# Mixed network: gating, MLP, recurrence, causal attention, routing and experts

A Trainium2 kernel in raw Bass, and a series of changes to it. Each change is traced through the code, then its result is given.

The kernel runs its layers as successive phases over 32 images of 1,025 tokens, with `H` and `XN` held in SBUF for the whole kernel and each phase taking its own tensors and its own semaphores, the latter cleared and returned by `P.clear`. Inside a phase each engine that takes part runs its own program in an `nc.Block`, mostly a loop over image pairs, and counting semaphores order producers against consumers. In attention, the tensor, scalar and vector engines walk the same step list (`MAIN` or `TAIL`) for each image: "s" scores, "m", "j" and "t" prepare the next image's row maxima, "w" weighs values, and "d", "r" and "o" divide and project. Two PSUM tensors `ps` alternate over the "s", "t" and "o" steps, three `Q`/`K` buffers rotate over images, and the sync engine loads image x + 1 while earlier ones are computed. Preset increments stand in for the steps that the first image does not have.

## The inputs

The reference program's inputs, by name, type and shape:

~~~text
x: float32 [32, 1, 224, 224]
cls_tok: float32 [1, 1, 64]
L0_tok_W: float32 [64, 49]
L0_tok_b: float32 [64]
L0_tok_pos: float32 [1, 1024, 64]
L0_attn_wq: float32 [64, 64]
L0_attn_wk: float32 [64, 64]
L0_attn_wv: float32 [64, 64]
L0_attn_wa: float32 [64, 128]
L0_attn_wg: float32 [64, 64]
L0_attn_wo: float32 [64, 64]
L0_attn_gn_weight: float32 [64]
L0_attn_gn_bias: float32 [64]
L0_attn_bias: float32 [64]
L0_ffn_attention_mask: float32 [8, 1, 1, 1024]
L0_ffn_wr: float32 [64, 1]
L0_ffn_br: float32 [1]
L0_ffn_w1: float32 [64, 256]
L0_ffn_b1: float32 [256]
L0_ffn_w2: float32 [256, 64]
L0_ffn_b2: float32 [64]
L1_attn_W_ih: float32 [64, 64]
L1_attn_W_hh: float32 [64, 64]
L1_attn_b_ih: float32 [64]
L1_attn_b_hh: float32 [64]
L1_ffn_ln1_w: float32 [64]
L1_ffn_ln2_w: float32 [64]
L1_ffn_wq: float32 [64, 64]
L1_ffn_wk: float32 [32, 64]
L1_ffn_wv: float32 [32, 64]
L1_ffn_wo: float32 [64, 64]
L1_ffn_router_w: float32 [8, 64]
L1_ffn_w1: float32 [8, 170, 64]
L1_ffn_w2: float32 [8, 64, 170]
L1_ffn_w3: float32 [8, 170, 64]
~~~

## The kernel

This version passes the check below. Parts that the changes do not touch are left out, as marked.

~~~python
import numpy as np
import concourse.bass as bass
from concourse import mybir
from contextlib import ExitStack
F32 = mybir.dt.float32
BF16 = mybir.dt.bfloat16
ALU = mybir.AluOpType
ACT = mybir.ActivationFunctionType
AX = mybir.AxisListType
B = 32
D = 64
T = 1025
CH = 257
HP = 2 * CH
TP = 2 * HP
PD = 49
KSEL = 511
NH, NKV, HD = 4, 2, 16
TB, NTB = 114, 9
SB, NSB = 128, 8
TC, NTC = 342, 3
TQ = TC * NTC
NE, HID = 8, 170
NTL = -(-NE * HID // 128)
RB = 103
NEG = -1.0e30
LOWEST = -3.4028234663852886e38
HUGE = 3.0e38
TERMS = [(0, 0), (0, 1), (1, 0), (1, 1), (0, 2), (2, 0)]
NT = len(TERMS)
class Place:
# ... lines 32 to 35 left out
    def sb(self, ctx, name, shape, dt=F32):
        return ctx.enter_context(self.nc.sbuf_tensor(name, shape, dt))
    def ps(self, ctx, name, shape, dt=F32):
        return ctx.enter_context(self.nc.psum_tensor(name, shape, dt))
    def sem(self, name):
        self.used.append(self.sems.enter_context(self.nc.semaphore(name)))
        return self.used[-1]
# ... lines 43 to 46 left out
            def _(sp):
                for s in used:
                    sp.sem_clear(s)
        self.sems.close()
def wait_alone(eng, sem, value, passed):
    eng.wait_ge(sem, value)
    eng.sem_inc(passed, 1)
def mm2(nc, out, lhsT, rhs, start=True, stop=True):
    for c in range(2):
        last = nc.tensor.matmul(out[:, c, 0:CH], lhsT, rhs[:, c, :], start=start, stop=stop)
    return last
# ... lines 58 to 66 left out
def load_phase(nc, P, dmas, name):
    ready = P.sem(f"{name}_consts")
    with nc.Block() as block:
        @block.sync
        def _(sp):
            for dst, src in dmas:
                sp.dma_start(dst, src).then_inc(ready, 16)
            sp.wait_ge(ready, 16 * len(dmas))
# ... lines 75 to 88 left out
            def _(sp):
                with sp.Fori(0, B // 2) as j:
                    for k in range(2):
                        i = 2 * j + k
                        sp.wait_ge(patch_free, i + 1)
                        sp.dma_start(patch[k][:], patches[:, i, :, :]).then_inc(patch_ready[k], 16)
            @block.tensor
            def _(pe):
                pe.sem_inc(patch_free, 2)
                with pe.Fori(0, B // 2) as j:
                    for k in range(2):
                        i = 2 * j + k
                        pe.wait_ge(patch_ready[k], 16 * j + 16)
                        pe.wait_ge(emb_free, i + 1)
                        last = mm2(nc, emb[k], wtok[:], patch[k])
                        last.then_inc(emb_ready, 1)
                        pe.wait_ge(emb_ready, i + 1)
                        pe.sem_inc(patch_free, 1)
# ... lines 107 to 117 left out
                        dve.wait_ge(emb_ready, i + 1)
                        nc.vector.tensor_tensor(H[:, i, :, :], emb[k][:, :, 0:CH], pos2,
                                                ALU.add).then_inc(emb_free, 1)
def norm_phase(nc, P, name, cst, src, dst, eps, centre, spill=None):
    with ExitStack() as c:
        sq = [P.sb(c, f"{name}_sq{k}", [128, 2, CH]) for k in range(2)]
        lg = [P.sb(c, f"{name}_lg{k}", [128, 2, CH]) for k in range(2)]
        rs = [P.sb(c, f"{name}_rs{k}", [128, 2, CH]) for k in range(2)]
        cen = [P.ps(c, f"{name}_cen{k}", [128, 2, 512]) for k in range(2)]
        var = [P.ps(c, f"{name}_var{k}", [128, 2, 512]) for k in range(2)]
        centred, squared, var_ready = (P.sem(f"{name}_{x}") for x in ("centred", "squared", "var_ready"))
        var_read, rstd_ready, normed = (P.sem(f"{name}_{x}") for x in ("var_read", "rstd_ready", "normed"))
        spilled = P.sem(f"{name}_spilled")
        with nc.Block() as block:
            if spill is not None:
                @block.sync
                def _(sp):
                    sp.dma_start(spill, src[:].rearrange("p b c n -> p (b c n)")).then_inc(spilled, 16)
                    sp.wait_ge(spilled, 16)
            @block.tensor
            def _(pe):
                with pe.Fori(0, B // 2) as j:
                    if centre:
                        for k in range(2):
                            i = 2 * j + k
# ... lines 143 to 150 left out
            def _(act):
                act.preload_act_table_set("natural_log_exp_and_others")
                act.sem_inc(var_read, 2)
                with act.Fori(0, B // 2) as j:
                    for k in range(2):
                        i = 2 * j + k
                        if centre:
                            act.wait_ge(centred, i + 1)
                            nc.scalar.activation(sq[k][:], cen[k][:, :, 0:CH], ACT.Square).then_inc(squared, 1)
                        else:
                            nc.scalar.activation(sq[k][:], src[:, i, :, :], ACT.Square).then_inc(squared, 1)
                    for k in range(2):
# ... lines 163 to 171 left out
            def _(dve):
                dve.sem_inc(normed, 2)
                with dve.Fori(0, B // 2) as j:
                    for k in range(2):
                        i = 2 * j + k
                        dve.wait_ge(rstd_ready, i + 1)
                        left = cen[k][:, :, 0:CH] if centre else src[:, i, :, :]
                        nc.vector.tensor_tensor(dst[:, i, :, :], left, rs[k][:], ALU.mult).then_inc(normed, 1)
# ... lines 180 to 191 left out
            def _(pe):
                pe.wait_ge(wo_scaled, 1)
                with pe.Fori(0, B // 2) as j:
                    for k in range(2):
                        i = 2 * j + k
                        pe.wait_ge(y_added, i + 1)
                        mm2(nc, g[k], wg[:], XN[:, i, :, :]).then_inc(g_ready, 1)
                    for k in range(2):
                        i = 2 * j + k
                        pe.wait_ge(silu_ready, i + 1)
                        mm2(nc, y[k], wo[:], sl[k]).then_inc(y_ready, 1)
            @block.scalar
            def _(act):
                act.preload_act_table_set("silu_and_others")
                with act.Fori(0, B // 2) as j:
                    for k in range(2):
                        i = 2 * j + k
                        act.wait_ge(g_ready, i + 1)
                        nc.scalar.activation(sl[k][:], g[k][:, :, 0:CH], ACT.Silu).then_inc(silu_ready, 1)
            @block.vector
            def _(dve):
                nc.vector.tensor_scalar(wo[:], wo[:], gnb[:, 0:1], None, ALU.mult).then_inc(wo_scaled, 1)
                dve.sem_inc(y_added, 2)
                with dve.Fori(0, B // 2) as j:
                    for k in range(2):
                        i = 2 * j + k
                        dve.wait_ge(y_ready, i + 1)
                        nc.vector.scalar_tensor_tensor(H[:, i, :, :], y[k][:, :, 0:CH], ab[:, 0:1], H[:, i, :, :],
                                                       ALU.add, ALU.add).then_inc(y_added, 1)
# ... lines 221 to 230 left out
            def _(pe):
                with pe.Fori(0, B // 2) as j:
                    for k in range(2):
                        i = 2 * j + k
                        pe.wait_ge(w_copied, i + 1)
                        mm2(nc, w[k], wr[:], XN[:, i, :, :]).then_inc(w_ready, 1)
            @block.scalar
            def _(act):
                act.sem_inc(w_copied, 2)
                for k in range(2):
                    act.sem_inc(stored[k], 32)
                with act.Fori(0, B // 2) as j:
                    for k in range(2):
                        i = 2 * j + k
                        act.wait_ge(w_ready, i + 1)
                        act.wait_ge(stored[k], 32 * j + 32)
                        nc.scalar.activation(row[k][:], w[k][:, :, 0:CH], ACT.Identity,
                                             bias=br[:, 0:1]).then_inc(w_copied, 1)
            @block.sync
            def _(sp):
                with sp.Fori(0, B // 2) as j:
                    for k in range(2):
                        i = 2 * j + k
                        sp.wait_ge(w_copied, i + 3)
                        for h in range(2):
                            sp.dma_start(wr_rows[bass.ds(i, 1), h, :],
                                         row[k][64 * h:64 * h + 1, :, :].rearrange("p c n -> p (c n)"))\
                                .then_inc(stored[k], 16)
                for k in range(2):
                    sp.wait_ge(stored[k], 32 * (B // 2) + 32)
def top_phase(nc, P, wr_rows, sel_rows):
    with ExitStack() as c:
# ... lines 263 to 267 left out
        with nc.Block() as block:
            @block.sync
            def _(sp):
                sp.dma_start(w[:], wr_rows.rearrange("b h n -> b (h n)")).then_inc(loaded, 16)
                sp.wait_ge(step, 2 + 128 + 3)
                sp.dma_start(sel_rows.rearrange("b h n -> b (h n)"), w[:]).then_inc(stored, 16)
                sp.wait_ge(stored, 16)
            @block.vector
            def _(dve):
# ... lines 277 to 287 left out
                nc.vector.tensor_tensor(w[:, 0:T], left[:, 0:T], w[:, 0:T], ALU.mult).then_inc(step, 1)
                nc.vector.memset(w[:, T:TP], 0.0).then_inc(step, 1)
def mlp_phase(nc, P, A, H, XN, sel_rows):
    with ExitStack() as c:
# ... lines 292 to 304 left out
            def _(sp):
                with sp.Fori(0, B // 2) as j:
                    for k in range(2):
                        i = 2 * j + k
                        sp.wait_ge(y_read, i + 1)
                        for h in range(2):
                            sp.dma_start(sel[k][64 * h:64 * h + 64, :, :].rearrange("p c n -> p (c n)"),
                                         sel_rows[bass.ds(i, 1), h, :].broadcast_to([64, HP]))\
                                .then_inc(sel_ready[k], 16)
# ... lines 314 to 329 left out
            def _(act):
                act.preload_act_table_set("gelu_apprx_tanh_and_others")
                act.sem_inc(gelu_ready, 2)
                with act.Fori(0, B // 2) as j:
                    for k in range(2):
                        i = 2 * j + k
                        for m in range(4):
                            act.wait_ge(u_ready, 4 * i + m + 1)
                            nc.scalar.activation(act_out[k][:, m, :, :], u[m % 2][:, :, 0:CH], ACT.Gelu_apprx_tanh,
                                                 bias=b1[:, m:m + 1]).then_inc(gelu_ready, 1)
            @block.gpsimd
            def _(pool):
                with pool.Fori(0, B // 2) as j:
                    for k in range(2):
                        i = 2 * j + k
                        nc.gpsimd.tensor_tensor(H[:, i, :, :], H[:, i, :, :], XN[:, i, :, :], op=ALU.add)\
                            .then_inc(r_ready, 1)
# ... lines 347 to 375 left out
            def _(pe):
                with pe.Fori(0, B // 2) as j:
                    for k in range(2):
                        i = 2 * j + k
                        for q in range(2):
                            nc.tensor.matmul(z[k][:, q, 0:CH], wih[:], XN[:, i, q, :], start=True, stop=False)
                        for q in range(2):
                            pe.wait_ge(tanh_done[q], i + 1)
                            nc.tensor.matmul(z[k][:, q, 0:CH], whh[:], hid[1 - k][:, q, :], start=False, stop=True)\
                                .then_inc(z_ready[q], 1)
# ... lines 386 to 409 left out
def qkv_phase(nc, P, A, HN, cst, parts_d, va_d):
    NQK = (NH + NKV) * HD
    with ExitStack() as c:
# ... lines 413 to 433 left out
        with nc.Block() as block:
            @block.vector
            def _(dve):
                nc.vector.tensor_scalar(wq[:], wq[:], ln1[:, 0:1], None, ALU.mult).then_inc(w_scaled, 1)
                for k in range(2):
                    nc.vector.memset(va[k][:, :, :, HD:32], 1.0).then_inc(ones_set, 1)
                    nc.vector.memset(va[k][:, NTB - 1, :, 0:HD], 0.0).then_inc(ones_set, 1)
                dve.wait_ge(ones_set, 4)
                dve.sem_inc(cos_done, 2)
# ... lines 443 to 479 left out
            def _(pe):
                pe.wait_ge(w_scaled, 1)
                with pe.Fori(0, B // 2) as j:
                    for k in range(2):
                        i = 2 * j + k
                        for h in range(2):
# ... lines 486 to 488 left out
                            for q in range(2):
                                pe.wait_ge(sin_done, 4 * i + 2 * h + q + 1)
                                nc.tensor.matmul(turned[q][0:NQK, 0:CH], wq[:, h, 1, 0:NQK], HN[:, i, q, :],
                                                 start=True, stop=True).then_inc(turned_ready, 1)
                        pe.wait_ge(v_copied, 2 * i + 4)
                        wait_alone(pe, va_done, i + 1, passed)
# ... lines 495 to 518 left out
            def _(pool):
                pool.sem_inc(d1_done, 2)
                pool.sem_inc(p3_done, 2)
                with pool.Fori(0, B // 2) as j:
                    for k in range(2):
                        i = 2 * j + k
                        pool.wait_ge(p1_done, i + 1)
                        pool.wait_ge(p3_done, i + 1)
                        nc.gpsimd.tensor_tensor(r1[k][:], qc[k][:], part[k][:, 0, :], op=ALU.subtract)\
                            .then_inc(d1_done, 1)
            @block.sync
            def _(sp):
                for k in range(2):
                    sp.sem_inc(stored[k], 64)
                with sp.Fori(0, B // 2) as j:
                    for k in range(2):
# ... lines 535 to 538 left out
                        for m, done in enumerate((p1_done, p2_done, p3_done)):
                            sp.wait_ge(done, i + (3 if m == 2 else 1))
                            sp.dma_start(parts_d[bass.ds(i, 1), m, :, :].rearrange("a p n -> (a p) n"),
                                         part[k][:, m, :]).then_inc(stored[k], 16)
                for k in range(2):
                    sp.wait_ge(stored[k], 64 * (B // 2) + 64)
def load_stacks(sp, parts_d, i, Q, K, arrived):
    for n, (a, b) in enumerate(TERMS):
        sp.dma_start(Q[HD * n:HD * n + HD, :, :],
                     parts_d[bass.ds(i, 1), a, 0:NH * HD, :].rearrange("z (h d) t -> d (z h) t", d=HD))\
            .then_inc(arrived, 16)
        sp.dma_start(K[HD * n:HD * n + HD, :, :],
                     parts_d[bass.ds(i, 1), b, NH * HD:(NH + NKV) * HD, :].rearrange("z (h d) t -> d (z h) t", d=HD))\
            .then_inc(arrived, 16)
def attention_phase(nc, P, A, XN, H, parts_d, va_d, cst):
    NR = HD * NT + 2
    NMX = 2 * NH * NTB
    with ExitStack() as c:
        Q = [P.sb(c, f"aq{k}", [NR, NH, TP], BF16) for k in range(3)]
        K = [P.sb(c, f"ak{k}", [NR, NKV, TP], BF16) for k in range(3)]
        mask1, mask2 = P.sb(c, "mask1", [TB, TB], BF16), P.sb(c, "mask2", [128, 128], BF16)
        mask1f, mask2f = P.sb(c, "mask1f", [TB, TB]), P.sb(c, "mask2f", [128, 128])
        wo, sel = P.sb(c, "attn_wo", [128, D]), P.sb(c, "attn_sel", [128, 128])
        mx = P.sb(c, "mx", [TB, NTB, NH])
        m2 = P.sb(c, "mx2", [TB, 4, NH, 2])
        m3 = P.sb(c, "mx3", [TB, NH * 3])
        nm = P.sb(c, "nm", [TB, 2, NH, NTB])
        nmh = P.sb(c, "nmh", [TB, NH, NTB], BF16)
        nmT = [P.sb(c, f"nmT{k}", [NMX, TB], BF16) for k in range(2)]
        free = H[:].rearrange("p b c n -> p (b c n)")
        at = [0]
        def carve(n):
            at[0] += n
            return free[:, at[0] - n:at[0]]
        V = [carve(NTB * NH * 32).rearrange("p (b n) -> p b n", b=NTB) for _ in range(2)]
        prob = [carve(NH * TC).rearrange("p (h n) -> p h n", h=NH) for _ in range(3)]
        yv, rec, yn, lden = ([carve(TC) for _ in range(2)] for _ in range(4))
        ps = [P.ps(c, f"att_ps{n}", [128, 2, 512]) for n in range(2)]
        mp = [P.ps(c, f"att_mp{n}", [128, 512]) for n in range(2)]
        av = [P.ps(c, f"att_av{n}", [128, 512]) for n in range(2)]
        load_phase(nc, P, [(mask1f[:], A["mask1"]), (mask2f[:], A["mask2"]), (wo[:], A["attn_wo"]),
                           (sel[:], A["attn_sel"])], "att")
        set_up = P.sem("att_set_up")
        with nc.Block() as block:
            @block.vector
            def _(dve):
                for k in range(3):
                    nc.vector.memset(K[k][HD * NT:NR, :, :], 1.0).then_inc(set_up, 1)
                nc.vector.tensor_copy(mask1[:], mask1f[:]).then_inc(set_up, 1)
                nc.vector.tensor_copy(mask2[:], mask2f[:]).then_inc(set_up, 1)
        stacks_in = [P.sem(f"att_stacks_in{k}") for k in range(3)]
        rest_in = [P.sem(f"att_rest_in{k}") for k in range(2)]
        scored, expd, summed = P.sem("att_scored"), P.sem("att_exp"), P.sem("att_summed")
        mscored, reduced, joined = P.sem("att_mscored"), P.sem("att_reduced"), P.sem("att_joined")
        hi, lo, turned, nm_copied = (P.sem(f"att_{x}") for x in ("hi", "lo", "turned", "nm_copied"))
        y_copied, den_ready, rec_done, y_normed = (P.sem(f"att_{x}") for x in ("y_copied", "den_ready", "rec_done", "y_normed"))
        ln_done, rec_ready, newton = (P.sem(f"att_{x}") for x in ("ln_done", "rec_ready", "newton"))
        o_ready, o_added, passed = P.sem("att_o_ready"), P.sem("att_o_added"), P.sem("att_passed")
        units = []
        for t in range(NTB):
            n = 1 if t < 4 else 2 if t < 8 else 3
            w = TB * (t + 1) // n
            units += [(t, h, z, w * z, w) for h in range(NH) for z in range(n)]
        NU = len(units)
        pieces = [(q, s, max(SB * s, TC * q)) for q in range(NTC) for s in range(NSB + 1) if SB * s < TC * (q + 1)]
        NPC = len(pieces)
        NEX = 2 * NPC
        ends = [max(p for p in range(NPC) if pieces[p][0] == q) for q in range(NTC)]
        S_IN, R_IN = 16 * 2 * NT, 16 * (2 * NH + 1)
        FIRST_M, LAST_M = 1, NEX - 11
        def steps(last):
            out, m = [], 0
            for p in range(NPC):
                for u in (2 * p, 2 * p + 1):
                    out.append(("s", u))
                    while not last and m < NU and u >= FIRST_M + m * (LAST_M - FIRST_M) // NU:
                        out.append(("m", m))
                        m += 1
                    if not last and u == LAST_M:
                        out.append(("j", 0))
                    if not last and u == LAST_M + 2:
                        out.append(("t", 0))
                out.append(("w", p - 1))
                for q in range(NTC):
                    if p == ends[q - 1] + 2 if q else p == 1:
                        out.append(("d", q - 1))
                    if p == ends[q - 1] + 3 if q else p == 2:
                        out.append(("r", q - 1))
                    if p == ends[q - 1] + 4 if q else p == 3:
                        out.append(("o", q - 1))
            if last:
                out += [("w", NPC - 1), ("d", NTC - 1), ("r", NTC - 1), ("o", NTC - 1)]
            return out
        MAIN, TAIL = steps(False), steps(True)
        slots = {id(x): [e for e in x if e[0] in "sto"] for x in (MAIN, TAIL)}
        assert len(slots[id(MAIN)]) % 2 == 0 and NU % 2 == 0
        def keys(s):
            return SB if s < NSB else 1
        def every_image(run, before):
            before()
            run(0, 0, 0, 0, 0, MAIN, True)
            with run.eng.Fori(0, (B - 2) // 6) as j:
                for z in range(1, 7):
                    run(6 * j + z, z % 2, 3 * j + z // 2, z % 3, 2 * j + z // 3, MAIN, False)
            run(B - 1, (B - 1) % 2, (B - 1) // 2, (B - 1) % 3, (B - 1) // 3, TAIL, False)
        with nc.Block() as block:
            @block.sync
            def _(sp):
                def load(x, g):
                    load_stacks(sp, parts_d, x, Q[g], K[g], stacks_in[g])
                def rows(x, b, g):
                    sp.dma_start(V[b].rearrange("p b n -> p (b n)"),
                                 va_d[bass.ds(x, 1), :, :].rearrange("a p n -> (a p) n")).then_inc(rest_in[b], 16)
                    sp.wait_ge(nm_copied, x + 1)
                    for a in range(2):
                        for h in range(NH):
                            r = NTB * (NH * a + h)
                            sp.dma_start(Q[g][HD * NT + a:HD * NT + a + 1, h, 0:TB * NTB].rearrange("p (t n) -> p t n", n=TB),
                                         nmT[b][r:r + NTB, :]).then_inc(rest_in[b], 16)
                load(0, 0)
                load(1, 1)
                rows(0, 0, 0)
                load(2, 2)
                rows(1, 1, 1)
                def next_image(x, z, more):
                    sp.wait_ge(summed, NPC * (x - 1) + 3)
                    if more:
                        load(x + 1, z % 3)
                    rows(x, z % 2, (z + 2) % 3)
                with sp.Fori(0, (B - 2) // 6 - 1) as j:
                    for z in range(6):
                        next_image(6 * j + z + 2, z, True)
                for z in range(6):
                    next_image(B - 6 + z, z, z < 5)
            @block.tensor
            def _(pe):
                def top_unit(n, x, g, wait):
                    t, h, z, s, w = units[n]
                    slot = mp[n % 2]
                    if wait:
                        pe.wait_ge(reduced, NU * x + n - 1)
                    edge = s + w == TB * (t + 1)
                    last = nc.tensor.matmul(slot[0:TB, 0:w], Q[g][0:HD * NT, h, TB * t:TB * t + TB],
                                            K[g][0:HD * NT, h // 2, s:s + w], start=True, stop=not edge)
                    if edge:
                        last = nc.tensor.matmul(slot[0:TB, w - TB:w], cst["ident16"][0:TB, 0:TB],
                                                mask1[:], start=False, stop=True)
                    last.then_inc(mscored, 1)
                def turn(slot, x):
# ... lines 688 to 690 left out
                def before():
                    pe.wait_ge(stacks_in[0], S_IN)
                    for n in range(NU):
                        top_unit(n, 0, 0, n >= 2)
                    turn(ps[1], 0)
                def image(i, b, half, g, third, order, first):
                    mine = slots[id(order)]
                    def slot_free(n):
                        kind, what = mine[n - 2] if n >= 2 else slots[id(MAIN)][n - 2]
                        img = i if n >= 2 else i - 1
                        if kind == "s":
                            pe.wait_ge(expd, NEX * (img + 1) + what + 1)
                        elif kind == "o":
                            pe.wait_ge(o_added, NTC * (img + 1) + what + 1)
                        else:
                            pe.wait_ge(nm_copied, img + 2)
                    def score(slot, u):
                        q, s, t0 = pieces[u // 2]
                        kv, w, m = u % 2, TC * (q + 1) - t0, keys(s)
                        for z in range(2):
# ... lines 711 to 714 left out
                            if edge:
                                last = nc.tensor.matmul(slot[0:m, z, 0:e - a], cst["ident16"], mask2[:, a:e],
                                                        start=False, stop=True)
                        last.then_inc(scored, 1)
                    def weigh(p):
                        v = V[b] if p >= 0 else V[1 - b]
                        q, s, t0 = pieces[p]
                        x = (NTC * b + (q if p >= 0 else -1)) % 2
                        w, m = TC * (q + 1) - t0, keys(s)
                        if s == 0:
                            pe.wait_ge(rec_done, NTC * i + q + 1)
                        wait_alone(pe, expd, NEX * (i + 1) + 2 * p + 2, passed)
                        for h in range(NH):
                            last = nc.tensor.matmul(av[x][32 * h:32 * h + 32, t0 - TC * q:TC],
                                                    v[0:m, s, 32 * h:32 * h + 32],
                                                    prob[p % 3][0:m, h, 0:w], start=(s == 0), stop=(p % NPC in ends))
                        last.then_inc(summed, 1)
                    def denominators(q):
                        x = (NTC * b + q) % 2
                        pe.wait_ge(y_copied, NTC * i + q + 1)
                        nc.tensor.matmul(av[x][:, 0:TC], sel[:], yv[x], start=True, stop=True).then_inc(den_ready, 1)
                    def project(slot, q):
                        x, t0 = (NTC * b + q) % 2, TC * (q % NTC)
                        pe.wait_ge(y_normed, NTC * i + q + 3)
                        for hf in range(2):
                            a, e = max(t0, HP * hf), min(t0 + TC, HP * hf + HP)
                            if a < e:
                                last = nc.tensor.matmul(slot[64 * hf:64 * hf + 64, 0, a - t0:e - t0],
                                                        wo[:], yn[x][:, a - t0:e - t0], start=True, stop=True)
                        last.then_inc(o_ready, 1)
                    pe.wait_ge(stacks_in[g], S_IN * third + S_IN)
                    pe.wait_ge(rest_in[b], R_IN * half + R_IN)
                    n = 0
                    for kind, what in order:
                        if first and kind in "wdro" and what < 0:
                            n += kind == "o"
                            continue
                        if kind in "sto":
                            slot_free(n)
                            slot = ps[n % 2]
                            n += 1
                        if kind == "s":
                            score(slot, what)
                        elif kind == "m":
                            if what == 0:
                                pe.wait_ge(stacks_in[(g + 1) % 3], S_IN * (third + (g == 2)) + S_IN)
                            top_unit(what, i + 1, (g + 1) % 3, True)
                        elif kind == "t":
                            turn(slot, i + 1)
                        elif kind == "w":
                            weigh(what)
                        elif kind == "d":
                            denominators(what)
                        elif kind == "o":
                            project(slot, what)
                image.eng = pe
                every_image(image, before)
            @block.scalar
            def _(act):
                act.preload_act_table_set("natural_log_exp_and_others")
                def image(i, b, half, g, third, order, first):
                    n = 0
                    for kind, u in order:
                        if kind == "d" and not (first and u < 0):
                            x = (NTC * b + u) % 2
                            act.wait_ge(den_ready, NTC * i + u + 1)
                            nc.scalar.activation(lden[x], av[x][:, 0:TC], ACT.Ln).then_inc(ln_done, 1)
                            act.wait_ge(ln_done, NTC * i + u + 1)
                            act.wait_ge(y_normed, NTC * i + u + 1)
                            nc.scalar.activation(rec[x], lden[x], ACT.Exp, scale=-1.0).then_inc(rec_ready, 1)
                        if kind == "s":
                            q, s, t0 = pieces[u // 2]
                            kv, w, m = u % 2, TC * (q + 1) - t0, keys(s)
                            act.wait_ge(scored, NEX * i + u + 1)
                            if kv == 0:
                                act.wait_ge(summed, NPC * i + u // 2 + 1)
                            nc.scalar.activation(prob[(u // 2) % 3][0:m, 2 * kv:2 * kv + 2, 0:w],
                                                 ps[n % 2][0:m, :, 0:w], ACT.Exp, scale=0.25).then_inc(expd, 1)
                        n += kind in "sto"
                image.eng = act
                every_image(image, lambda: act.sem_inc(expd, NEX))
            @block.vector
            def _(dve):
                def reduce(n, x):
                    t, h, z, s, w = units[n]
                    dve.wait_ge(mscored, NU * x + n + 1)
                    if t < 4:
                        out = mx[:, t, h:h + 1]
# ... lines 803 to 807 left out
                def join(x):
                    dve.wait_ge(reduced, NU * x + NU)
                    nc.vector.tensor_reduce(mx[:, 4:8, :], m2[:], axis=AX.X, op=ALU.max).then_inc(joined, 1)
                    nc.vector.tensor_reduce(mx[:, 8, :], m3[:].rearrange("p (h c) -> p h c", c=3),
# ... lines 812 to 822 left out
                def before():
                    dve.sem_inc(summed, 3)
                    dve.sem_inc(rec_done, 2)
                    dve.sem_inc(y_normed, 2)
                    dve.sem_inc(o_added, NTC)
                    for n in range(NU):
                        reduce(n, 0)
                    join(0)
                    copy_turned(ps[1], 0, 0)
                def image(i, b, half, g, third, order, first):
                    n = 0
                    for kind, what in order:
                        slot = ps[n % 2]
                        n += kind in "sto"
                        if first and kind in "wdro" and what < 0:
                            continue
                        if kind == "m":
                            reduce(what, i + 1)
                        elif kind == "j":
                            join(i + 1)
                        elif kind == "t":
                            copy_turned(slot, i + 1, 1 - b)
                        elif kind == "w" and what % NPC in ends:
                            q = pieces[what][0] if what >= 0 else -1
                            x = (NTC * b + q) % 2
                            dve.wait_ge(summed, NPC * i + what + 1 + 3)
                            dve.wait_ge(y_normed, NTC * i + q + 1)
                            nc.vector.tensor_copy(yv[x], av[x][:, 0:TC]).then_inc(y_copied, 1)
                        elif kind == "r":
                            x = (NTC * b + what) % 2
                            dve.wait_ge(rec_ready, NTC * i + what + 1)
                            nc.vector.tensor_tensor(lden[x], rec[x], av[x][:, 0:TC], ALU.mult).then_inc(rec_done, 1)
                            dve.wait_ge(rec_done, NTC * i + what + 3)
                            nc.vector.scalar_tensor_tensor(rec[x], lden[x], -2.0, rec[x], ALU.add, ALU.mult)\
                                .then_inc(newton, 1)
                            dve.wait_ge(newton, NTC * i + what + 1)
                            nc.vector.scalar_tensor_tensor(yn[x], rec[x], -1.0, yv[x], ALU.mult, ALU.mult)\
                                .then_inc(y_normed, 1)
                        elif kind == "o":
                            dve.wait_ge(o_ready, NTC * i + what + 1)
                            img, t0 = (i if what >= 0 else i - 1), TC * (what % NTC)
                            flatx = XN[:, img, :, :].rearrange("p c n -> p (c n)")
                            for hf in range(2):
                                a, e = max(t0, HP * hf), min(t0 + TC, HP * hf + HP)
                                if a < e:
                                    r, cs = slice(64 * hf, 64 * hf + 64), slice(a - HP * hf, e - HP * hf)
# ... lines 869 to 872 left out
                every_image(image, before)
                dve.wait_ge(o_added, NTC * B + NTC)
def router_phase(nc, P, A, FL, cst, we_d):
    E2 = 2 * NE
    NB_ = 5
    with ExitStack() as c:
        rw, ln2 = P.sb(c, "rw", [128, E2]), P.sb(c, "ln2r", [128, 1])
        lg = [P.sb(c, f"lg{k}", [E2, NB_ * RB]) for k in range(2)]
        LT = P.sb(c, "LT", [RB, B, NB_ * E2])
# ... lines 882 to 919 left out
                def _(act):
                    with act.Fori(0, B // 2) as j:
                        for k in range(2):
                            i = 2 * j + k
                            act.wait_ge(turned, i + 1)
                            nc.scalar.activation(LT[:, i, :], tp[k][:, 0:NB_ * E2], ACT.Copy).then_inc(lt_copied, 1)
        NG = B * NB_ * 2
# ... lines 927 to 935 left out
            def wide(x):
                return x[:].broadcast_to([RB, NG, NE])
# ... lines 938 to 940 left out
                def _(act):
                    act.preload_act_table_set("exp_and_others")
                    act.wait_ge(e_ready, 1)
                    nc.scalar.activation(pr, pr, ACT.Exp).then_inc(e_done, 1)
# ... lines 945 to 974 left out
        with ExitStack() as cc:
            NRW = NB_ * E2
            WT = P.sb(cc, "WT", [NRW, B, RB])
# ... lines 978 to 983 left out
            with nc.Block() as block:
                @block.scalar
                def _(act):
                    with act.Fori(0, B // 2) as j:
                        for k in range(2):
                            i = 2 * j + k
                            act.wait_ge(copied, i + 1)
                            nc.scalar.activation(st[:, k, :], LT[:, i, :], ACT.Copy).then_inc(staged, 1)
                @block.tensor
                def _(pe):
                    with pe.Fori(0, B // 2) as j:
                        for k in range(2):
                            i = 2 * j + k
                            pe.wait_ge(staged, i + 1)
                            nc.tensor.transpose(wp[k][:], st[:, k, :], cst["ident"][0:RB, 0:RB]).then_inc(turned2, 1)
                @block.vector
                def _(dve):
                    dve.sem_inc(copied, 2)
                    with dve.Fori(0, B // 2) as j:
                        for k in range(2):
                            i = 2 * j + k
                            dve.wait_ge(turned2, i + 1)
                            nc.vector.tensor_copy(WT[:, i, :], wp[k][:]).then_inc(copied, 1)
                    dve.wait_ge(copied, B + 2)
                    cut(nc, cut_done, dve, WT[:], parts[:, 0], rest[:], parts[:, 1], parts[:, 2], 0)
                @block.sync
                def _(sp):
                    for a, n in ((0, 1), (1, 3), (2, 4)):
                        sp.wait_ge(cut_done, n)
                        for b in range(NB_):
                            sp.dma_start(we_d[a, :, :, RB * b:RB * b + RB], parts[E2 * b:E2 * b + E2, a, :, :])\
                                .then_inc(stored, 16)
                    sp.wait_ge(stored, 16 * 3 * NB_)
def expert_phase(nc, P, A, XN, FL, h4_d, we_d, out_d):
    with ExitStack() as c:
# ... lines 1019 to 1061 left out
        NLD = 16 * (8 + 6)
        NU = 2 * NTL
        with nc.Block() as block:
# ... lines 1065 to 1102 left out
            def _(pe):
                pe.sem_inc(image_read, 2)
                with pe.Fori(0, B // 2) as j:
                    for k in range(2):
# ... lines 1107 to 1115 left out
                        def second(t, q):
                            if q == 0:
                                pe.wait_ge(weighted, NU * i + 2 * t + 2 + 4)
                                if t == 0:
                                    pe.wait_ge(y_read, i + 1)
# ... lines 1121 to 1125 left out
                        for t in range(NTL):
                            for h in range(2):
# ... lines 1128 to 1138 left out
                                if t >= 1:
                                    second(t - 1, h)
                        pe.wait_ge(w_ready, NU * i + NU)
                        pe.sem_inc(image_read, 1)
                        for q in range(2):
                            second(NTL - 1, q)
            @block.scalar
            def _(act):
# ... lines 1147 to 1150 left out
                with act.Fori(0, B // 2) as j:
                    for k in range(2):
                        i = 2 * j + k
                        for u in range(NU):
                            act.wait_ge(g_ready, NU * i + u + 1)
                            act.wait_ge(gated, NU * i + u + 1)
                            nc.scalar.activation(sl[u % 2][:], gp[:, :, 0:CH], ACT.Silu).then_inc(silu_done, 1)
                        act.wait_ge(y_read, i + 2)
# ... lines 1159 to 1162 left out
            def _(dve):
# ... lines 1164 to 1167 left out
                with dve.Fori(0, B // 2) as j:
                    for k in range(2):
                        i = 2 * j + k
                        for u in range(NU):
                            n = NU * i + u
                            t, h = u // 2, u % 2
                            buf = hu[2 * (t % 2) + h]
# ... lines 1175 to 1186 left out
def build(nc, A, out_d):
    with ExitStack() as ctx:
        P = Place(nc)
        H = P.sb(ctx, "H", [128, B, 2, CH])
        XN = P.sb(ctx, "XN", [128, B, 2, CH])
        ident, centre, average = (P.sb(ctx, n, [128, 128]) for n in ("ident", "centre", "average"))
        ident16 = P.sb(ctx, "ident16", [128, 128], BF16)
        cst = {"ident": ident, "centre": centre[:], "average": average[:], "ident16": ident16[:]}
        def dram(name, shape, dt=F32):
            return nc.dram_tensor(name, shape, dt, kind="Internal").ap()
        wr_rows, sel_rows = dram("wr_rows", [B, 2, HP]), dram("sel_rows", [B, 2, HP])
        h4_d = dram("h4_d", [128, B * HP])
        parts_d = dram("parts_d", [B, 3, (NH + NKV) * HD, TP], BF16)
        va_d = dram("va_d", [B, 128, NTB * NH * 32])
        we_d = dram("we_d", [3, 2 * NE, B, 5 * RB], BF16)
        load_phase(nc, P, [(ident[:], A["ident"]), (centre[:], A["centre"]), (average[:], A["average"])], "common")
        ident_cast = P.sem("ident_cast")
        with nc.Block() as block:
            @block.vector
            def _(dve):
                nc.vector.tensor_copy(ident16[:], ident[:]).then_inc(ident_cast, 1)
        embed_phase(nc, P, A, H)
        P.clear()
        norm_phase(nc, P, "n1", cst, H, XN, 1e-5, True)
        P.clear()
        gate_phase(nc, P, A, H, XN)
        P.clear()
        norm_phase(nc, P, "n2", cst, H, XN, 1e-5, True)
        P.clear()
        token_weight_phase(nc, P, A, XN, wr_rows)
# ... lines 1217 to 1220 left out
        P.clear()
        norm_phase(nc, P, "n3", cst, H, XN, 1e-5, True)
        P.clear()
        rnn_phase(nc, P, A, H, XN)
        P.clear()
        norm_phase(nc, P, "n4", cst, H, XN, 1e-5, True, spill=h4_d)
        P.clear()
        norm_phase(nc, P, "n5", cst, XN, H, 1e-6, False)
        P.clear()
        qkv_phase(nc, P, A, H, cst, parts_d, va_d)
        P.clear()
        attention_phase(nc, P, A, XN, H, parts_d, va_d, cst)
# ... lines 1233 to 1244 left out
def layouts(x):
    f = {k: np.asarray(v) for k, v in x.items()}
    r = {}
    def col(v):
        return np.ascontiguousarray(np.tile(v.reshape(-1), 2)[:, None])
# ... lines 1250 to 1267 left out
    r["b1"] = np.tile(f["L0_ffn_b1"].reshape(4, D).T, (2, 1))
# ... lines 1269 to 1283 left out
    for name in ("w1", "w3"):
        w = np.zeros((NTL * 128, D), np.float32)
        w[0:NE * HID] = f[f"L1_ffn_{name}"].reshape(NE * HID, D)
        r[f"ex_{name}"] = np.tile(w.T, (2, 1))
# ... lines 1288 to 1291 left out
def tables():
# ... lines 1293 to 1300 left out
    r["cos"] = np.tile(np.cos(ang), (NH + NKV, 1)).astype(np.float32)
    r["sin"] = np.tile(np.sin(ang) * sign, (NH + NKV, 1)).astype(np.float32)
# ... lines 1303 to 1312 left out
    r["spread"] = np.tile(z, (3, 1))
    r["rank"] = np.tile(np.arange(NE, 0, -1, dtype=np.float32), (RB, 1))
    return r
def kernel(**inputs):
# ... lines 1317 to 1320 left out
    A = {n: nc.dram_tensor(f"in_{n}", a.shape, mybir.dt.from_np(a.dtype), kind="ExternalInput").ap()
         for n, a in arrays.items()}
    out_d = nc.dram_tensor("out_0", (128, B * HP), F32, kind="ExternalOutput").ap()
# ... lines 1324 to 1328 left out
~~~

## The check

Each version is built for the chip and then run in the instruction-level simulator with its race detector on. The run must end, and the outputs must be finite and agree with the reference within bounds. A version can fail by a data race (a PSUM bank conflict among them), a semaphore race, a deadlock, NaN or inf, wrong values, a read of memory that it has not written, or a refusal by the build. The simulator fills memory that was never written with NaN and refuses most reads of bytes that still belong to an earlier tile.

## Change 1, to the kernel above

~~~diff
--- before.py
+++ after.py
@@ -605,29 +605,27 @@
         NEX = 2 * NPC
         ends = [max(p for p in range(NPC) if pieces[p][0] == q) for q in range(NTC)]
         S_IN, R_IN = 16 * 2 * NT, 16 * (2 * NH + 1)
-        FIRST_M, LAST_M = 1, NEX - 11
+        FIRST_M = 1
         def steps(last):
             out, m = [], 0
             for p in range(NPC):
                 for u in (2 * p, 2 * p + 1):
                     out.append(("s", u))
-                    while not last and m < NU and u >= FIRST_M + m * (LAST_M - FIRST_M) // NU:
+                    while not last and m < NU and u >= FIRST_M + m * (NEX - 3 - FIRST_M) // NU:
                         out.append(("m", m))
                         m += 1
-                    if not last and u == LAST_M:
+                    if not last and u == NEX - 3:
                         out.append(("j", 0))
-                    if not last and u == LAST_M + 2:
+                    if not last and u == NEX - 1:
                         out.append(("t", 0))
                 out.append(("w", p - 1))
                 for q in range(NTC):
                     if p == ends[q - 1] + 2 if q else p == 1:
                         out.append(("d", q - 1))
-                    if p == ends[q - 1] + 3 if q else p == 2:
-                        out.append(("r", q - 1))
                     if p == ends[q - 1] + 4 if q else p == 3:
                         out.append(("o", q - 1))
             if last:
-                out += [("w", NPC - 1), ("d", NTC - 1), ("r", NTC - 1), ("o", NTC - 1)]
+                out += [("w", NPC - 1), ("d", NTC - 1), ("o", NTC - 1)]
             return out
         MAIN, TAIL = steps(False), steps(True)
         slots = {id(x): [e for e in x if e[0] in "sto"] for x in (MAIN, TAIL)}
@@ -746,7 +744,7 @@
                     pe.wait_ge(rest_in[b], R_IN * half + R_IN)
                     n = 0
                     for kind, what in order:
-                        if first and kind in "wdro" and what < 0:
+                        if first and kind in "wdo" and what < 0:
                             n += kind == "o"
                             continue
                         if kind in "sto":
@@ -834,7 +832,7 @@
                     for kind, what in order:
                         slot = ps[n % 2]
                         n += kind in "sto"
-                        if first and kind in "wdro" and what < 0:
+                        if first and kind in "wdo" and what < 0:
                             continue
                         if kind == "m":
                             reduce(what, i + 1)
@@ -848,7 +846,7 @@
                             dve.wait_ge(summed, NPC * i + what + 1 + 3)
                             dve.wait_ge(y_normed, NTC * i + q + 1)
                             nc.vector.tensor_copy(yv[x], av[x][:, 0:TC]).then_inc(y_copied, 1)
-                        elif kind == "r":
+                        elif kind == "d":
                             x = (NTC * b + what) % 2
                             dve.wait_ge(rec_ready, NTC * i + what + 1)
                             nc.vector.tensor_tensor(lden[x], rec[x], av[x][:, 0:TC], ALU.mult).then_inc(rec_done, 1)
@@ -1196,7 +1194,7 @@
             return nc.dram_tensor(name, shape, dt, kind="Internal").ap()
         wr_rows, sel_rows = dram("wr_rows", [B, 2, HP]), dram("sel_rows", [B, 2, HP])
         h4_d = dram("h4_d", [128, B * HP])
-        parts_d = dram("parts_d", [B, 3, (NH + NKV) * HD, TP], BF16)
+        parts_d = dram("parts_d", [B + 1, 3, (NH + NKV) * HD, TP], BF16)
         va_d = dram("va_d", [B, 128, NTB * NH * 32])
         we_d = dram("we_d", [3, 2 * NE, B, 5 * RB], BF16)
         load_phase(nc, P, [(ident[:], A["ident"]), (centre[:], A["centre"]), (average[:], A["average"])], "common")
~~~

The change folds the vector engine's "r" step into "d", moves the join and turn steps to the end of `MAIN`, and gives `parts_d` one more image. Two things are to be checked: whether the vector engine's `rec_ready` wait at "d" depends only on work reachable without its later steps, and whether `slot_free` names the right last users of `ps` across images.

`NPC` is 18, `NEX` 36 and `ends` [2, 8, 17]. In the list, "d" of 0 stands in round p = 4 and its copy into `yv` at "w" in round 3. `rec_ready` needs `den_ready`, which needs `y_copied` from that earlier "w". The tensor engine's waits before this "d" name earlier entries too: `reduced` of unit n - 2, `o_added` of "o" -1 before score 9, and `rec_done` of 3i + 2, which two presets and the divisions through "d" -1 supply. The scalar engine's `y_normed` wait reaches two divisions back. "d" of -1 and 1 stand in rounds 1 and 10, after copies in rounds 0 and 9, and `TAIL` closes with "w" of 17 before "d" of 2, so the vector engine's `rec_ready` wait never needs its own later step.

`MAIN` holds 36 "s", 3 "o" and one "t": 40 entries, so slot parity carries over. The last two are score 35 in `ps[0]` and "t" in `ps[1]`. The next image's first slots wait for `expd` 36(i + 1) and `nm_copied` i + 1, exactly those users. For image 0 these are the preset 36 and `copy_turned(ps[1], 0, 0)`. Loads stop at image 31, so the spare image of `parts_d` is never read.

Verdict: it passes the check.

Result: the version passed the check.

## Change 2, on top of change 1

~~~diff
--- before.py
+++ after.py
@@ -1194,7 +1194,7 @@
             return nc.dram_tensor(name, shape, dt, kind="Internal").ap()
         wr_rows, sel_rows = dram("wr_rows", [B, 2, HP]), dram("sel_rows", [B, 2, HP])
         h4_d = dram("h4_d", [128, B * HP])
-        parts_d = dram("parts_d", [B + 1, 3, (NH + NKV) * HD, TP], BF16)
+        parts_d = dram("parts_d", [B, 3, (NH + NKV) * HD, TP], BF16)
         va_d = dram("va_d", [B, 128, NTB * NH * 32])
         we_d = dram("we_d", [3, 2 * NE, B, 5 * RB], BF16)
         load_phase(nc, P, [(ident[:], A["ident"]), (centre[:], A["centre"]), (average[:], A["average"])], "common")
~~~

The change returns the first dimension of `parts_d` from `B + 1` to `B` and leaves every loop and schedule as it was. Two things are to be checked: whether every image index that `load_stacks` receives from the sync engine's `load` calls stays below `B`, and whether the stores of `qkv_phase` into `parts_d` stay within those `B` images.

`load(0, 0)`, `load(1, 1)` and `load(2, 2)` name images 0 to 2. The dynamic loop runs (32 - 2) // 6 - 1 = 4 rounds of six, so `6 * j + z + 2` covers 2 to 25 and `load(x + 1, z % 3)` names 3 to 26. The unrolled six have x from 26 to 31. Their flag is `z < 5`, so they load 27 to 31, and x = 31 calls only `rows`. The indices are 0 to 31, each once, all below `B`. The counts agree: buffer 1 receives images 1, 4, up to 31, which is 11 × 192 = 2,112, and image 31 waits for `S_IN * 10 + S_IN`, also 2,112.

The sync loop of `qkv_phase` runs 16 rounds of two images; with `i = 2 * j + k`, as the phase's other loops print it, it stores images 0 to 31, with `m` from 0 to 2. `TERMS` names only 0, 1 and 2 in that dimension. The closing waits of `64 * (B // 2) + 64` hold the sync engine until the counted stores have landed. The image is the outermost dimension, so the shorter shape leaves each image's offset as it was. What is stored and what is read are the same 32 images.

Verdict: it passes the check.

Result: the version passed the check.

## Change 3, on top of change 1

~~~diff
--- before.py
+++ after.py
@@ -658,16 +658,12 @@
                 rows(0, 0, 0)
                 load(2, 2)
                 rows(1, 1, 1)
-                def next_image(x, z, more):
-                    sp.wait_ge(summed, NPC * (x - 1) + 3)
-                    if more:
+                with sp.Fori(0, (B - 2) // 6) as j:
+                    for z in range(6):
+                        x = 6 * j + z + 2
+                        sp.wait_ge(summed, NPC * (x - 1) + 3)
                         load(x + 1, z % 3)
-                    rows(x, z % 2, (z + 2) % 3)
-                with sp.Fori(0, (B - 2) // 6 - 1) as j:
-                    for z in range(6):
-                        next_image(6 * j + z + 2, z, True)
-                for z in range(6):
-                    next_image(B - 6 + z, z, z < 5)
+                        rows(x, z % 2, (z + 2) % 3)
             @block.tensor
             def _(pe):
                 def top_unit(n, x, g, wait):
~~~

The change replaces `next_image` and its unrolled last six images with one loop of `(B - 2) // 6` rounds that calls `load(x + 1, z % 3)` for every `x`. Two things are to be checked: whether `qkv_phase` has written every image of `parts_d` that `load` reads, and whether every transfer counted on `stacks_in` is complete before its semaphore is cleared and its buffers are released.

`qkv_phase` stores with `i = 2 * j + k`, j below 16 and k below 2, so it writes images 0 to 31 of `parts_d`. The tensor has `B + 1` = 33 images, so index 32 lies inside its shape and receives none of those stores. The new loop has 5 rounds. In the last, j = 4 and z = 5 give x = 31. The wait on `summed` is then 18 × 30 + 3 = 543, which image 29's last "w" meets, and `load(32, 2)` is issued. Its first transfer reads 64 rows of 1,028 values of image 32, which the simulator still holds as NaN. The version fails at that read.

The same call also adds counts that no wait on `stacks_in[2]` names. Its twelve transfers raise `stacks_in[2]` to 11 × 192 = 2,112, while image 29, the last to use buffer 2, waits for 1,920. The sync program ends after `rows(31, 1, 1)` without awaiting them itself. The bad source is met at the first transfer. On a chip the unwritten values would harm no output, since images 30 and 31 use buffers 0 and 1.

Verdict: it produces NaN or inf.

Result: the version produced NaN or inf.

~~~text
NonfiniteError: parts_d has 65792 nan elements, 100%
~~~
